# A change to a kernel

A Trainium2 kernel in raw Bass. Each change is traced through the code before it is run; then its result is given, and at the end why.

## The inputs

The reference program's inputs, by name, type and shape:

~~~text
x: float32 [6250, 128]
src: int32 [100000]
dst: int32 [100000]
edge_attr_32: float32 [100000, 32]
edge_weight: float32 [100000]
L0_gnn_W1: float32 [128, 128]
L0_gnn_b1: float32 [128]
L0_gnn_W2: float32 [128, 1]
L0_gnn_b2: float32 [1]
L0_gnn_W4: float32 [128, 128]
L0_gnn_b4: float32 [128]
L1_gnn_W0: float32 [128, 128]
L1_gnn_b0: float32 [128]
L1_gnn_W1: float32 [128, 128]
L1_gnn_b1: float32 [128]
L1_gnn_attention: float32 [2, 4, 32]
L1_gnn_scale: float32 [2, 4, 32]
L1_gnn_offset: float32 [2, 4, 32]
L2_gnn_Wq: float32 [128, 128]
L2_gnn_bq: float32 [128]
L2_gnn_Wk: float32 [128, 128]
L2_gnn_bk: float32 [128]
L2_gnn_Wv: float32 [128, 128]
L2_gnn_bv: float32 [128]
L2_gnn_We: float32 [32, 8]
L2_gnn_be: float32 [8]
L2_gnn_Wo: float32 [128, 128]
L2_gnn_bo: float32 [128]
L2_gnn_ln1_g: float32 [128]
L2_gnn_ln1_b: float32 [128]
L2_gnn_W1: float32 [128, 512]
L2_gnn_b1: float32 [512]
L2_gnn_W2: float32 [512, 128]
L2_gnn_b2: float32 [128]
L2_gnn_ln2_g: float32 [128]
L2_gnn_ln2_b: float32 [128]
L3_gnn_W1: float32 [128, 128]
L3_gnn_a_src1: float32 [4, 32]
L3_gnn_a_dst1: float32 [4, 32]
L3_gnn_b1: float32 [128]
L3_gnn_W2: float32 [128, 128]
L3_gnn_a_src2: float32 [4, 32]
L3_gnn_a_dst2: float32 [4, 32]
L3_gnn_b2: float32 [128]
~~~

## The kernel

This version passes the check below. Parts that the changes do not touch are left out, as marked.

~~~python
import concourse.bass as bass
from concourse import mybir
from contextlib import ExitStack
F32 = mybir.dt.float32
I32 = mybir.dt.int32
BF16 = mybir.dt.bfloat16
ALU = mybir.AluOpType
ACT = mybir.ActivationFunctionType
AX = mybir.AxisListType
N = 6250
E = 100000
D = 128
P = 128
CH = 784
EP = P * CH
B = 14
NG = CH // B
IT = NG // 2
NB = 49
NP = NB * P
KB = 7
KG = NB // KB
LASTV = E - (P - 1) * CH
ROWS = N - (NB - 1) * P
BIG = 1e30
BQ = EP // P
NS = 4
M0 = 14
ZS = 3
# ... lines 30 to 35 stand in the diff
GW = [256, 136, 264, 136, 136]
VO = [128, 0, 128, 0, 0]
SW = [129, 136, 144, 136, 136]
ZW = [ROW, ROW, ROW, 4, 4]
GMAX, SMAX = max(GW), max(SW)
BIAS = ["L0_gnn_b1", "L0_gnn_W2", "L0_gnn_b4", "L1_gnn_b0", "L1_gnn_b1", "att", "scale0", "scale1",
        "offset0", "offset1", "L2_gnn_bq", "L2_gnn_bk", "L2_gnn_bv", "L2_gnn_bo", "L2_gnn_b2", "L2_gnn_ln1_g",
        "L2_gnn_ln1_b", "L2_gnn_ln2_g", "L2_gnn_ln2_b", "L3_gnn_b1", "L3_gnn_b2",
        "L3_gnn_a_src1", "L3_gnn_a_dst1", "L3_gnn_a_src2", "L3_gnn_a_dst2"]
class Steps:
    def __init__(self, sem, start=0):
        self.sem, self.count = sem, start
    def add(self, by=1):
        self.count += by
    def value(self):
        return self.count
def build(nc, a, out):
    with ExitStack() as ctx:
        def sb(name, shape, dt=F32):
            return ctx.enter_context(nc.sbuf_tensor(name, shape, dt))
        def sem(name):
            return ctx.enter_context(nc.semaphore(name))
        def dram(name, shape, dt=F32):
            return nc.dram_tensor(name, shape, dt, kind="Internal").ap()
        table = {p: dram(f"table{p}", [NP, GW[p]]) for p in TURN}
        dst_table = [dram(f"dst_table{p}", [NP, ZW[p]]) for p in range(5)]
        spread_wide = dram("spread_wide", [EP, ROW])
        spread_slim = dram("spread_slim", [EP, 4])
        spread = [spread_wide, spread_wide, spread_wide, spread_slim, spread_slim]
        states_by_width = {w: dram(f"states{w}", [EP + 1, w]) for w in sorted(set(SW))}
        states = [states_by_width[w] for w in SW]
        attr_tail = dram("attr_tail", [CH, 32])
        ends = dram("ends", [NP, 1])
        ends_src = dram("ends_src", [NP, 1])
        low_rows = dram("low_rows", [CH, P], BF16)
        by_src = dram("by_src", [EP, ITEM])
        rows = sb("rows", [P, 2 * B * GMAX])
        dstf = sb("dstf", [P, 2, B, ROW])
        sums = sb("sums", [P, 2 * B * SMAX])
        msg = sb("msg", [P, B * max(FW)])
# ... lines 76 to 82 stand in the diff
        place = sb("place", [P, 2, B], I32)
        spot = sb("spot", [P, B])
        ew = sb("ew", [P, CH])
        bias = sb("bias", [P, len(BIAS), D])
        ident = sb("ident", [P, P])
        ones = sb("ones", [P, P])
        onesb = sb("onesb", [P, P], BF16)
        bias3 = sb("bias3", [P, 2 * D], BF16)
        bias3f = sb("bias3f", [P, 2 * D], BF16)
        lncol = sb("lncol", [P, 2])
        chains = [sb(f"chain{k}", [P, P]) for k in range(2)]
        fars = [sb(f"far{k}", [P, P]) for k in range(2)]
        WA = [sb(f"WA{p}", [P, 256 if p < 3 else 136]) for p in range(5)]
        Wv = sb("Wv", [P, D])
        Wo = sb("Wo", [P, D])
        W1 = sb("W1", [P, 4 * D])
        W2 = sb("W2", [P, 4, D])
        Web = sb("Web", [P, 32])
        beb = sb("beb", [P, 8])
        b2b = sb("b2b", [P, 1])
# ... lines 103 to 109 stand in the diff
        fm = sb("fm", [P, 8 * (B + 1)])
        mx = sb("mx", [P, 8 * (B + 1)])
        df = sb("df", [P, 8 * (B + 1)])
        wt = sb("wt", [P, 2, B])
        nidx = sb("nidx", [P, 3, NB + KB], I32)
        indeg = sb("indeg", [P, NB])
        small = sb("small", [P, 12, 56])
        fixi = sb("fixi", [P, 4], I32)
        fixr = sb("fixr", [P, SMAX])
        fixm = sb("fixm", [P, 4, 8])
        fixk = sb("fixk", [P, 16])
        zrow = sb("zrow", [P, ROW])
        chunkf = sb("chunkf", [P, 3])
        firstk = chunkf[:, 2:3]
        stage = rows[:, 0:KB * GMAX]
        first_stage = [stage, rows[:, KB * (GMAX + P):KB * (GMAX + 3 * P)]]
        nrows = [sums[:, k * KB * SMAX:(k + 1) * KB * SMAX] for k in range(NS)]
        o = KB * GMAX
        xT = rows[:, o:o + KB * P]
        t1 = rows[:, o + KB * P:o + 2 * KB * P].rearrange("p (b d) -> p b d", d=P)
        t2 = rows[:, o + 2 * KB * P:o + 3 * KB * P].rearrange("p (b d) -> p b d", d=P)
        o += 3 * KB * P
        zsts = [rows[:, o + k * KB * ROW:o + (k + 1) * KB * ROW] for k in range(ZS)]
        slim_at = 4 * KB * P
        x1s = [t2, rows[:, o:o + KB * P].rearrange("p (b d) -> p b d", d=P)]
        yq = rows[:, o + KB * P:o + 2 * KB * P].rearrange("p (b d) -> p b d", d=P)
        mixed = [t1, yq]
        f3 = msg[:, 0:KB * D].rearrange("p (b d) -> p b d", d=D)
# ... lines 138 to 146 left out
        def hot(tile, at, w):
            half = B * w // 2
            return tile[:, at:at + half].bitcast(BF16).rearrange("p (b w) -> p b w", b=B)
        def hot_turned(tile, at, w):
            half = B * w // 2
            return tile[:, at:at + half].bitcast(BF16).rearrange("p (w b) -> p w b", b=B)
        dsti = ebuf[:, 0:CH].bitcast(I32)
        dstF = ebuf[:, CH:2 * CH]
        coli = ebuf[:, 2 * CH:2 * CH + P].bitcast(I32)
        nodei = ebuf[:, 2 * CH + P:2 * CH + P + NB].bitcast(I32)
# ... lines 157 to 174 left out
        highi = dflat[:, 0:CH].bitcast(I32)
# ... lines 176 to 180 left out
        lowT = msg[0:LB, 0:7 * P // 2].bitcast(BF16).rearrange("r (b c) -> r b c", b=7)
        zeros = sums[:, 0:B * ROW]
        dhotL = [hot_turned(rows, s * ntile // 2, P) for s in range(2)]
        dhotH = [hot_turned(rows, ntile + s * (B * NB // 2), NB) for s in range(2)]
        o = ntile + B * NB
        dlowb = rows[:, o:o + CH // 2].bitcast(BF16)
        dhighb = rows[:, o + CH // 2:o + CH].bitcast(BF16)
        o += CH
        dcnt = rows[:, o:o + NB]
        dincl = rows[:, o + 64:o + 64 + NB]
        begf = rows[:, o + 128:o + 128 + NB]
        dends = rows[:, o + 192:o + 192 + NB]
        dhas = rows[:, o + 256:o + 256 + NB]
        dscr = rows[:, o + 320:o + 320 + NB]
# ... lines 195 to 199 left out
        parts3f = [rows[:, o + k * D:o + (k + 1) * D].bitcast(BF16) for k in range(3)]
        rest3f = rows[:, o + 3 * D:o + 5 * D]
        outer = dflat[:, 512:512 + 2 * ITEM].rearrange("p (e k) -> p e k", k=ITEM)
        cslast = [outer[:, e, ITEM - 1:ITEM] for e in range(2)]
        hotL = [hot_turned(rows, s * ntile // 2, P) for s in range(2)]
        same = [hot(rows, ntile + s * ntile // 2, P) for s in range(2)]
        hotH = [hot_turned(rows, 2 * ntile + s * (B * NB // 2), NB) for s in range(2)]
        o = 2 * ntile + B * NB
        picked = rows[:, o:o + B * NB].rearrange("p (b w) -> p b w", w=NB)
        o += B * NB
        lows = [hot(msg, s * ntile // 2, P) for s in range(2)]
# ... lines 211 to 215 left out
        srows = [rows[:, k * (B + 1) * ITEM:(k + 1) * (B + 1) * ITEM].rearrange("p (b k) -> p b k", k=ITEM) for k in range(3)]
        attrT = rows[:, 3 * (B + 1) * ITEM:3 * (B + 1) * ITEM + 512]
        exqs = [rows[:, 6760 + k * 64:6760 + k * 64 + 4 * (B + 1)] for k in range(2)]
# ... lines 219 to 228 left out
        chain_gate = rows[:, 5120:5120 + (B + 1) * 132]
# ... lines 230 to 252 left out
        src_in = sem("src_in")
# ... lines 254 to 303 left out
        sort_out = [sem(f"sort_out{s}") for s in range(2)]
        built = sem("built")
        prefix_done = sem("prefix_done")
        cell_ready = sem("cell_ready")
        ranks_done = sem("ranks_done")
        gate_ready = sem("gate_ready")
        msg_ready = sem("msg_ready")
        hold_step = sem("hold_step")
        acc_step = sem("acc_step")
        firstsrc_ready = sem("firstsrc_ready")
        ends1_ready = sem("ends1_ready")
        ends1_T = sem("ends1_T")
        ends1_copied = sem("ends1_copied")
        ends1_saved = sem("ends1_saved")
        first1_end = sem("first1_end")
        diag1_ready = sem("diag1_ready")
        diag1_done = sem("diag1_done")
        order_open = sem("order_open")
        order_ready = sem("order_ready")
# ... lines 323 to 329 stand in the diff
        dst_used = sem("dst_used")
        attr_landed = [sem(f"attr_landed{s}") for s in range(2)]
        attr_turned = sem("attr_turned")
        attr_copied = sem("attr_copied")
        ebias_done = sem("ebias_done")
        ebias_kept = sem("ebias_kept")
        scores_ready = sem("scores_ready")
        weights_ready = sem("weights_ready")
        sums_ready = sem("sums_ready")
        sums_saved = [sem(f"sums_saved{s}") for s in range(2)]
        st_diag = sem("st_diag")
        st_max = sem("st_max")
        st_diff = sem("st_diff")
        st_exp = sem("st_exp")
        st_turn = sem("st_turn")
        st_copy = sem("st_copy")
        st_carry = sem("st_carry")
        fix_in = sem("fix_in")
        fix_pair = sem("fix_pair")
# ... lines 349 to 371 left out
        n_kept = sem("n_kept")
# ... lines 373 to 377 left out
        n_ff2 = sem("n_ff2")
        ff2_read = sem("ff2_read")
        tab_saved = sem("tab_saved")
        dtab_saved = sem("dtab_saved")
        scattered = [sem(f"scattered{k}") for k in range(ZS)]
        zfirst_in = sem("zfirst_in")
        slim_in = sem("slim_in")
        outp = sem("outp")
        def bb(name):
            return BIAS.index(name)
        def grp(it):
            return bass.ds(it * KB, KB)
        def zslot(ph, g):
            if ph < 3:
                return zsts[g % ZS]
            return dflat[:, slim_at + g % ZS * KB * 4:slim_at + (g % ZS + 1) * KB * 4]
        def nrow_at(ph, g):
            turns = -(-(KG - g % NS) // NS)
            return 16 * KB * ((ph - 1) * turns + g // NS + 1)
# ... lines 397 to 402 stand in the diff
        block = ctx.enter_context(nc.Block())
        XS = [1, 1, 1, 3, 1, 0]
        MSG_PARTS = [1, 5, 9, 13]
        @block.sync
        def _(sp):
            for q, by in ((rows_used, 2), (sums_saved[0], 16), (sums_saved[1], 16),
                          (dst_used, 2), (attr_turned, 2), (attr_copied, 1), (ebias_done, 1), (ebias_kept, 1),
                          (dhist_used, 2), (built, 2)):
                sp.sem_inc(q, by)
            def chunks(tile, name, done):
                flat = a[name]
                for lo, hi in SPLIT:
                    sp.dma_start(tile[lo:hi, 0:CH], flat[lo * CH:hi * CH].rearrange("(p c) -> p c", c=CH)).then_inc(done, 16)
                sp.dma_start(tile[P - 1:P, 0:LASTV], flat[(P - 1) * CH:E].rearrange("(p c) -> p c", p=1)).then_inc(done, 16)
            n = [0]
            def load_bias(how, name):
                how(bias[:, bb(name), :], a[name].rearrange("(o d) -> o d", o=1).to_broadcast([P, D]))
            def load(dst_ap, src_ap):
                sp.dma_start(dst_ap, src_ap).then_inc(loaded, 16)
                n[0] += 1
            def load_rest():
                for name in BIAS:
                    if name not in ("L0_gnn_b1", "L0_gnn_b4"):
                        load_bias(load, name)
                load(beb[:, :], a["L2_gnn_be"].rearrange("(o d) -> o d", o=1).to_broadcast([P, 8]))
                load(b2b[:, :], a["L0_gnn_b2"].rearrange("(o d) -> o d", o=1).to_broadcast([P, 1]))
                load(b1c[:, :], a["L2_gnn_b1"])
                load(lncol[:, 0:1], a["L2_gnn_ln1_g"].rearrange("(p o) -> p o", o=1))
                load(lncol[:, 1:2], a["L2_gnn_ln1_b"].rearrange("(p o) -> p o", o=1))
                load(WA[1][:, 0:D], a["L1_gnn_W0"])
                load(WA[1][:, D:2 * D], a["L1_gnn_W1"])
                load(WA[2][:, 0:D], a["L2_gnn_Wq"])
                load(WA[2][:, D:2 * D], a["L2_gnn_Wk"])
                load(WA[3][:, 0:D], a["L3_gnn_W1"])
                load(WA[4][:, 0:D], a["L3_gnn_W2"])
                load(Wv[:, :], a["L2_gnn_Wv"])
                load(Wo[:, :], a["L2_gnn_Wo"])
                load(W1[:, :], a["L2_gnn_W1"])
                load(W2[:, :, :], a["L2_gnn_W2"].rearrange("(c p) n -> p c n", p=P))
                for k in range(4):
                    load(Web[32 * k:32 * k + 32, 8 * k:8 * k + 8], a["L2_gnn_We"])
# ... lines 444 to 447 left out
            chunks(src, "src", src_in)
# ... lines 449 to 462 left out
            sp.wait_ge(ends_copied, 1)
            sp.dma_start(ends.rearrange("(b p) o -> b (p o)", p=P), endT).then_inc(ends_saved, 16)
            low_all = low_rows.rearrange("r c -> (r c)").rearrange("(o n) -> o n", o=1)
            by_chunk = by_src.rearrange("(p c) k -> p c k", c=CH)
            def low_digits(g):
                sp.wait_ge(built, g + 1)
                sp.dma_start(lows[g % 2].rearrange("p b c -> p (b c)"),
                             low_all[:, g * ntile:(g + 1) * ntile].to_broadcast([P, ntile])).then_inc(low_landed[g % 2], 16)
            def sorted_rows(g):
                if g >= 3:
                    sp.wait_ge(sorted_used, g - 2)
                    sp.wait_ge(tail_scaled, g - 2)
                lo = g * B - int(g > 0)
                sp.dma_start(srows[g % 3][:, int(g == 0):B + 1, :].rearrange("p b k -> p (b k)"),
                             by_chunk[:, lo:(g + 1) * B, :].rearrange("p b k -> p (b k)")).then_inc(sorted_landed[g % 3], 16)
            def edge_features(g):
                s = g % 2
                sp.wait_ge(attr_turned, g + 1)
                at = bass.ds(g * (B * 32), B * 32)
# ... lines 482 to 487 stand in the diff
                        sp.wait_ge(n_stage, KG * ph + g + 1)
                        if ph != 1:
                            sp.dma_start(table[ph].rearrange("(b p) w -> p b w", p=P)[:, grp(g), :],
                                         stage[:, 0:KB * GW[ph]].rearrange("p (b w) -> p b w", b=KB)).then_inc(tab_saved, 16)
                        sp.dma_start(dst_table[ph].rearrange("(b p) w -> p b w", p=P)[:, grp(g), :],
                                     zslot(ph, g)[:, 0:KB * ZW[ph]].rearrange("p (b w) -> p b w", b=KB)).then_inc(dtab_saved, 16)
                else:
                    for g in range(KG - 1):
                        sp.wait_ge(n_stage, KG * ph + g + 1)
                        sp.dma_start(out[0:(NB - 1) * P, :].rearrange("(b p) w -> p b w", p=P)[:, grp(g), :],
                                     X[:, grp(g), :]).then_inc(outp, 16)
                    sp.wait_ge(n_stage, KG * 6)
                    sp.dma_start(out[(NB - KB) * P:(NB - 1) * P, :].rearrange("(b p) w -> p b w", p=P),
                                 X[:, NB - KB:NB - 1, :]).then_inc(outp, 16)
                    sp.dma_start(out[(NB - 1) * P:N, :], X[0:ROWS, NB - 1, :]).then_inc(outp, 16)
                    sp.wait_ge(outp, 16 * (KG + 1))
                    continue
                if ph == 0:
                    sp.wait_ge(lowT_copied, 1)
                    sp.dma_start(low_rows.rearrange("(b r) c -> r b c", r=LB), lowT).then_inc(low_saved, 16)
                    sp.wait_ge(consts, 1)
                    load_rest()
                if ph == 1:
                    sp.wait_ge(low_saved, 16)
                    sp.wait_ge(sort_open, 1)
                    low_digits(0)
                view = spread[ph].rearrange("(p c) d -> p c d", c=CH)
                for g in range(KG - ZS, KG):
                    sp.wait_ge(scattered[g % ZS], scattered_at(ph, g))
                if ph == 0:
# ... lines 518 to 523 stand in the diff
                        sp.dma_start(dstf[:, g % 2, :, :].rearrange("p b d -> p (b d)"),
                                     view[:, g * B:(g + 1) * B, :].rearrange("p b d -> p (b d)")).then_inc(dst_landed[g % 2], 16)
                        if ph == 1 and g < NG - 1:
                            low_digits(g + 1)
                if ph == 0:
                    sp.wait_ge(ends1_copied, 1)
                    sp.dma_start(ends_src.rearrange("(b p) o -> b (p o)", p=P), endT).then_inc(ends1_saved, 16)
                if ph == 1:
                    for s in range(2):
                        sp.wait_ge(sort_out[s], 16 * B * IT)
                    sp.dma_start(outer[:, 0, :], by_chunk[:, 0, :]).then_inc(keys_in, 16)
                    sp.dma_start(outer[:, 1, :], by_chunk[:, CH - 1, :]).then_inc(keys_in, 16)
                    for g in range(3):
                        sorted_rows(g)
                    sp.wait_ge(attr_ready, 32)
                    edge_features(0)
                    edge_features(1)
                    for g in range(2, NG):
                        if g + 1 < NG:
                            sorted_rows(g + 1)
                        edge_features(g)
        @block.gpsimd
        def _(pool):
            pool.memset(dsti, N).then_inc(zero_tile, 1)
            pool.wait_ge(zero_tile, 1)
            pool.memset(src[:, :], N).then_inc(zero_tile, 1)
# ... lines 550 to 566 left out
            def scatter_edges():
                for g in range(NG):
# ... lines 569 to 571 left out
                    for j in range(B):
                        pool.indirect_dma_start(by_src[:, :], bass.IndirectOffsetOnAxis(ap=place[:, s, j:j + 1], axis=0),
                                                payload[:, s, j, :], None).then_inc(sort_out[s], 16)
            def gather_sums(ph, g):
# ... lines 576 to 579 left out
                for b in range(KB):
                    k = g * KB + b
                    pool.indirect_dma_start(nrows[g % NS][:, b * w:(b + 1) * w], None, states[ph - 1][:, :],
                                            bass.IndirectOffsetOnAxis(ap=nidx[:, order, k:k + 1], axis=0)).then_inc(nrow_in[g % NS], 16)
            def spread_rows(ph, g):
                pool.wait_ge(n_stage, KG * ph + g + 1)
                for b in range(KB):
                    k = g * KB + b
                    pool.indirect_dma_start(spread[ph][:, :], bass.IndirectOffsetOnAxis(ap=nidx[:, 1, k:k + 1], axis=0),
                                            zslot(ph, g)[:, b * ZW[ph]:(b + 1) * ZW[ph]], None,
                                            bounds_check=EP - 1, oob_is_err=False).then_inc(scattered[g % ZS], 16)
            for ph in range(6):
# ... lines 592 to 602 left out
                if ph == 5:
                    continue
                if ph == 0:
                    pool.wait_ge(first_ready, 1)
                    pool.wait_ge(ends_saved, 16)
                    pool.indirect_dma_start(firstk[:, 0:1], None, ends[:, :],
                                            bass.IndirectOffsetOnAxis(ap=fixi[:, 1:2], axis=0)).then_inc(first_end, 16)
# ... lines 610 to 613 left out
                    pool.wait_ge(dtab_saved, 16 * KG * ph)
                pool.indirect_dma_start(zrow[:, 0:ZW[ph]], None, dst_table[ph][:, :],
                                        bass.IndirectOffsetOnAxis(ap=fixi[:, 0:1], axis=0)).then_inc(zfirst_in, 16)
                def spreads_landed():
                    for g in range(KG - ZS, KG):
                        pool.wait_ge(scattered[g % ZS], scattered_at(ph, g))
                if ph == 1:
                    spreads_landed()
                    scatter_edges()
                    pool.wait_ge(firstsrc_ready, 1)
                    pool.wait_ge(ends1_saved, 16)
                    pool.indirect_dma_start(firstk[:, 0:1], None, ends_src[:, :],
                                            bass.IndirectOffsetOnAxis(ap=fixi[:, 2:3], axis=0)).then_inc(first1_end, 16)
                    pool.wait_ge(order_ready, 1)
                    for k in range(3):
                        pool.wait_ge(pass_saved[k], 16 * -(-(NG - k) // 3))
                else:
                    if ph == 0:
                        for k in range(2):
# ... lines 633 to 649 stand in the diff
                k = 2 if ph == 1 else 1
                pool.indirect_dma_start(fixr[:, 0:SW[ph]], None, states[ph][:, :],
                                        bass.IndirectOffsetOnAxis(ap=fixi[:, k:k + 1], axis=0)).then_inc(fix_in, 16)
                pool.wait_ge(fix_ready, ph + 1)
                pool.indirect_dma_start(states[ph][:, :], bass.IndirectOffsetOnAxis(ap=fixi[:, k:k + 1], axis=0),
                                        fixr[:, 0:SW[ph]], None).then_inc(fix_out, 16)
                pool.wait_ge(fix_out, 16 * (ph + 1))
        @block.tensor
        def _(pe):
            def turn(blocks, src_of):
                for b in range(blocks):
                    last = pe.transpose(psT[:, b * P:(b + 1) * P], src_of(b), ident[:, :])
                return last
            pe.wait_ge(pool_const, 8)
            pe.wait_ge(consts, 1)
            pe.matmul(dcells, ident[:, :], zrow[:, 0:NB], start=True, stop=True)
            pe.matmul(cells, ident[:, :], zrow[:, 0:NB], start=True, stop=True)
            for g in range(NG):
                s = g % 2
# ... lines 669 to 716 left out
            def rank_edges():
                pe.wait_ge(built, 3)
                prefixes(0)
                for g in range(NG):
                    s = g % 2
                    pe.wait_ge(cell_ready, g + 1)
                    for lo, hi, at in RANKS:
                        for j in range(lo, hi):
                            t = psA[:, at + (j - lo) * NB:at + (j - lo + 1) * NB]
# ... lines 726 to 734 left out
            for ph in range(5):
# ... lines 736 to 819 left out
                if ph == 1:
# ... lines 821 to 825 left out
                    for it in range(IT):
                        for s in range(2):
                            g = it * 2 + s
                            pe.wait_ge(attr_landed[s], it * 48 + 48)
# ... lines 830 to 844 left out
                if ph == 0:
                    pe.matmul(psX[:, 0:F], chains[0][:, :], last[:, 0:F], start=True, stop=True).then_inc(st_carry, 1)
                    source_bases()
                    continue
# ... lines 849 to 862 left out
        def _(act):
# ... lines 864 to 876 left out
            def save_first_tables(g):
                act.wait_ge(n_stage, g + 1)
                act.dma_start(table[0].rearrange("(b p) w -> p b w", p=P)[:, grp(g), :],
                              first_stage[g % 2][:, 0:KB * GW[0]].rearrange("p (b w) -> p b w", b=KB)).then_inc(tab_first[g % 2], 16)
# ... lines 881 to 883 left out
            act.activation(endT, psX[0:NB, 128:128 + P], ACT.Copy).then_inc(ends_copied, 1)
            def low_digits():
                act.wait_ge(lowT_done, 1)
                act.activation(lowT[:, 0:4, :].rearrange("r b c -> r (b c)"), psT[0:LB, 0:512], ACT.Copy)
                act.activation(lowT[:, 4:7, :].rearrange("r b c -> r (b c)"), psT[0:LB, 512:7 * P], ACT.Copy).then_inc(lowT_copied, 1)
            def source_ends():
                act.wait_ge(ends1_T, 1)
                act.wait_ge(ends_saved, 16)
                act.activation(endT, psT[0:NB, 0:P], ACT.Copy).then_inc(ends1_copied, 1)
            def payloads():
                act.wait_ge(ones_ready, 1)
                act.wait_ge(ew_in, 48)
                act.wait_ge(src_in, 48)
                for g in range(NG):
# ... lines 898 to 901 left out
                    act.activation(payload[:, s, :, 0:ROW].rearrange("p b (h d) -> p b h d", d=33)[:, :, :, 0:32],
                                   heldS[:, :, 0:D].rearrange("p b (h d) -> p b h d", d=32), ACT.Copy)
                    act.activation(payload[:, s, :, ROW:ROW + 4], heldS[:, :, D:ROW], ACT.Copy).then_inc(held_copied, 1)
                    act.activation(payload[:, s, :, ITEM - 2], ew[:, ce], ACT.Copy)
                    act.activation(payload[:, s, :, ITEM - 1], src[:, ce], ACT.Copy).then_inc(payload_ready, 1)
            def sorted_pass():
# ... lines 908 to 911 left out
                def scale_tail(g):
                    act.wait_ge(weighed, g + 1)
                    for j in range(AR, B):
                        for h in range(4):
                            w = h * (B + 1) + j + 1
                            m = act.activation(psA[:, msg_at[j] + 33 * h:msg_at[j] + 33 * (h + 1)], srows[g % 3][:, j + 1, 33 * h:33 * (h + 1)],
                                               ACT.Copy, scale=exqs[g % 2][:, w:w + 1])
                    m.then_inc(tail_scaled, 1)
                exponentials(0)
                for g in range(NG):
                    scale_tail(g)
                    act.wait_ge(attr_turned, g + 3)
                    act.activation(attrT[:, 0:3 * P], psT[:, 0:3 * P], ACT.Copy)
                    act.activation(attrT[0:64, 3 * P:4 * P], psT[0:64, 3 * P:4 * P], ACT.Copy).then_inc(attr_copied, 1)
# ... lines 926 to 934 left out
            for ph in range(6):
                def turned(how=ACT.Copy):
# ... lines 937 to 963 left out
                def evict(g):
# ... lines 965 to 972 left out
                    act.activation(msg[:, 0:KB * D].rearrange("p (b d) -> p b d", d=D), mm256[:, :, 0:D], ACT.Relu).then_inc(n_evict, 1)
# ... lines 974 to 978 left out
                def features(g):
# ... lines 980 to 986 left out
                    if ph == 4:
# ... lines 988 to 991 left out
                        act.activation(aux[:, grp(g), 0:D], mm256[:, :, 0:D], ACT.Copy).then_inc(own_kept, 1)
# ... lines 993 to 1000 left out
                    if ph in (1, 2):
                        act.activation(X[:, grp(g), :], fresh[g % 2] if ph == 2 else t1[:, :, 0:D], ACT.Copy).then_inc(n_kept, 1)
                def keep(g):
                    turned()
                    act.activation(X[:, grp(g), :], yqs[g % 2], ACT.Copy).then_inc(n_kept, 1)
# ... lines 1006 to 1023 left out
                    outer_second(KG - 1)
                    keep(KG - 1)
                if ph in (4, 5):
                    exponentials(0)
                for g in range(KG if ph != 3 else 0):
                    features(g)
                    if ph == 0 and g:
                        save_first_tables(g - 1)
                    if ph == 1 and g:
                        root(1, 28, 1)
                    if ph == 1:
                        evict(g)
                if ph == 0:
                    save_first_tables(KG - 1)
                if ph == 1:
                    root(1, 28, 1)
                if ph == 5:
                    normed(KG - 1)
                    continue
                H, d1, F, W = HEADS[ph], HD1[ph], FW[ph], SW[ph]
# ... lines 1044 to 1053 stand in the diff
                if ph >= 3:
                    act.wait_ge(n_stage, KG * (ph + 1))
                    act.wait_ge(n_kept, 3 * KG)
                    chain_gates(0)
                for it in range(IT if ph != 1 else 0):
                    for s in range(2):
                        g = it * 2 + s
                        act.wait_ge(scores_ready, g + (1 + ph * NG))
                        if ph == 0:
                            act.activation(ex[:, s * B:(s + 1) * B], ex[:, s * B:(s + 1) * B], ACT.Exp, scale=-1.0, bias=b2b[:, 0:1]).then_inc(gate_ready, 1)
                            act.wait_ge(weights_ready, g + 1)
                            for j in range(B):
                                at = (s * B + j) * GW[0] + D
                                m = act.activation(gated[:, j * D:(j + 1) * D], rows[:, at:at + D], ACT.Copy, scale=wt[:, s, j:j + 1])
                                if j in MSG_PARTS[:-1]:
                                    m.then_inc(msg_ready, 1)
                            m.then_inc(rows_used, 1)
                        else:
                            n = H * (B + 1)
                            act.activation((chain_exq if ph >= 3 else exq)[:, 0:n], df[:, 0:n], ACT.Exp).then_inc(weights_ready, 1)
                            act.wait_ge(sums_saved[s], it * 16 + (16 + 16 * IT * TURN[ph]))
                            mx3, sc3, nf3 = (t[:, 0:n].rearrange("p (h b) -> p h b", h=H) for t in (mx, sc, nf))
                            S3 = sums[:, s * B * W:(s + 1) * B * W].rearrange("p (b w) -> p b w", b=B)
                            m = act.activation(S3[:, :, F:F + H].rearrange("p b h -> p h b"), mx3[:, :, 1:B + 1], ACT.Copy)
                            if g < NG - 1:
                                act.activation(sc3[:, :, 0], mx3[:, :, B], ACT.Copy)
# ... lines 1080 to 1087 stand in the diff
                            if g < NG - 1:
                                chain_gates(g + 1)
                            act.wait_ge(states_turned, g + 1 + (ph - 3) * NG)
                        if ph:
                            act.wait_ge(next_ready, g + 1 + TURN[ph] * NG - NG)
                        act.dma_start(states[ph][0:EP, :].rearrange("(p c) w -> p c w", c=CH)[:, bass.ds(g * B, B), :].rearrange("p b w -> p (b w)"),
                                      sums[:, s * B * W:(s + 1) * B * W]).then_inc(sums_saved[s], 16)
                if ph == 0:
                    source_ends()
                    continue
                act.wait_ge(st_diff, ph)
                act.activation(dflat[:, 1024:1024 + H * P], dflat[:, 1024:1024 + H * P], ACT.Exp).then_inc(st_exp, 1)
                act.wait_ge(st_turn, ph)
                for k in range(H // 4):
                    m = act.activation(dflat[:, 2048 + k * 512:2048 + (k + 1) * 512], psM[:, 2 + k, :], ACT.Copy)
                m.then_inc(st_copy, 1)
                act.wait_ge(fix_pair, ph)
                act.activation(fixm[:, 2:4, 0:H], fixm[:, 0:2, 0:H], ACT.Exp).then_inc(fix_exp, 1)
        @block.vector
        def _(dve):
# ... lines 1108 to 1121 left out
            def ts(o_, a_, s1, op0, s2=None, op1=None):
                if op1 is None:
# ... lines 1124 to 1173 left out
            def source_digits():
                dve.wait_ge(src_in, 48)
                link(ts(highi, src[:, 0:CH], 7, ALU.arith_shift_right))
                link(dve.tensor_copy(highf, highi))
                link(dve.tensor_copy(keyf, src[:, 0:CH]))
# ... lines 1179 to 1245 left out
            def hold_row(holds, g, j):
                if j:
                    dve.wait_ge(hold_step, holds.value())
                elif g:
                    dve.wait_ge(held_copied, g)
                    dve.wait_ge(dst_landed[g % 2], 16 + 16 * IT + 16 * (g // 2))
# ... lines 1252 to 1272 left out
            def place_edges(holds, g):
# ... lines 1274 to 1282 left out
                for k, (lo, hi, at) in enumerate(RANKS):
                    m = tt(picked[:, lo:hi, :], psA[:, at:at + (hi - lo) * NB].rearrange("p (b w) -> p b w", w=NB),
# ... lines 1285 to 1302 left out
            def sort_edges():
# ... lines 1304 to 1314 left out
                dve.wait_ge(dst_landed[0], 16 + 16 * IT)
# ... lines 1316 to 1347 left out
            kp = Steps(n_kept)
# ... lines 1349 to 1378 left out
            def norm(t, tmp, h, o_, last=None):
# ... lines 1380 to 1388 left out
                if last is None:
# ... lines 1390 to 1525 left out
            for ph in range(6):
                if ph < 5:
                    st4 = stage[:, 0:KB * GW[ph]].rearrange("p (b w) -> p b w", b=KB)
# ... lines 1529 to 1531 left out
                    elif ph == 2:
                        link(dve.memset(h4(st4[:, :, D:GW[2]], 8)[:, :, :, 16:17], 1.0))
# ... lines 1534 to 1551 left out
                def outer_first(g):
                    y = yqs[g % 2]
                    dve.wait_ge(x1_ready, g + 1)
                    dve.wait_ge(n_kept, kp.value() - min(g, 1))
# ... lines 1556 to 1567 left out
                    link(ts(r.bitcast(I32), v.bitcast(I32), 1, ALU.arith_shift_right))
                    link(ts(r.bitcast(I32), r.bitcast(I32), -1.0, ALU.mult, float(0x5f3759df), ALU.add))
# ... lines 1570 to 1592 left out
                def features(g, first=False):
                    Xg = X[:, grp(g), :]
                    Ag = aux[:, grp(g), 0:D]
                    if ph == 2 and not first:
                        if g >= 2:
                            dve.wait_ge(n_t, tn.value() - 1)
                            dve.wait_ge(n_kept, kp.value() - 1)
                    elif not first and ph < 5:
                        dve.wait_ge(n_t, tn.value())
                    if ph == 1 and not first or ph in (2, 4) and first:
                        dve.wait_ge(n_kept, kp.value())
# ... lines 1604 to 1652 left out
                def tables(g):
# ... lines 1654 to 1656 left out
                    if ph == 0:
                        st4 = first_stage[g % 2][:, 0:KB * GW[0]].rearrange("p (b w) -> p b w", b=KB)
                        if g >= 2:
                            dve.wait_ge(tab_first[g % 2], 16 * (g // 2))
                    else:
                        st4 = stage[:, 0:KB * GW[ph]].rearrange("p (b w) -> p b w", b=KB)
                        if g and ph != 1:
                            dve.wait_ge(tab_saved, 16 * (KG * (TURN[ph] - 1) + g))
# ... lines 1665 to 1690 left out
                    if ph == 2:
                        link(tt(st4[:, :, 0:D], m1, bcol("L2_gnn_bq"), ALU.add))
                        link(tt(h4(st4[:, :, D:GW[2]], 8)[:, :, :, 0:16], h4(mmX, 8), h4(bcol("L2_gnn_bv"), 8), ALU.add))
# ... lines 1694 to 1741 left out
                if ph == 5:
                    take_spread()
                    continue
# ... lines 1745 to 1773 left out
                if ph != 1:
                    for s in range(2):
                        dve.wait_ge(sums_saved[s], 16 + 16 * IT * TURN[ph])
                    link(dve.memset(sums[:, (2 * B - 1) * W:2 * B * W], 0.0))
                    if ph >= 3:
                        dve.wait_ge(n_kept, kp.value())
# ... lines 1780 to 1785 left out
                ru = Steps(rows_used, 2 + NG * TURN.get(ph, 0))
# ... lines 1787 to 1803 left out
                    if j < B - 1:
                        m.then_inc(hold_step, 1)
                        holds.add()
                    else:
                        m.then_inc(dst_used, 1)
                        du.add()
                def turned_messages(g, G3, Sp):
                    eq = hb(chain_exq)
                    by_feature = chain_msg.rearrange("p (h d b) -> p h d b", h=H, b=B + 1)
                    dve.wait_ge(weights_ready, g + (1 + NG * ph))
                    if g:
                        dve.wait_ge(states_turned, g + (ph - 3) * NG)
                    note(tt(by_feature[:, :, :, 0], Sp[:, 0:F].rearrange("p (h d) -> p h d", h=H), eq[:, :, 0].unsqueeze(2).to_broadcast([P, H, d1]), ALU.mult))
                    dve.wait_ge(gates_ready, g + 1 + (ph - 3) * NG)
                    tell(tt(by_feature[:, :, :, 1:B + 1].rearrange("p h d b -> p b h d"), h4(G3[:, :, 0:F], H),
                            eq[:, :, 1:B + 1].rearrange("p h b -> p b h").unsqueeze(3).to_broadcast([P, B, H, d1]), ALU.mult), ru)
                    dve.wait_ge(dve_step, st.value())
                    tell(dve.tensor_tensor_scan(chain_msg, chain_gate, chain_msg, 0.0, ALU.mult, ALU.add), su)
                def turn(it, last):
# ... lines 1823 to 1833 stand in the diff
                            link(stt(G1, G1, 0.0, w2p.unsqueeze(1).to_broadcast([P, B, D]), ALU.max, ALU.mult))
                            if g >= M0:
                                mark_sources(g)
                            tell(red(ex[:, s * B:(s + 1) * B], G1), sr)
                            dve.wait_ge(gate_ready, g + 1)
                            link(ts(wt[:, s, :], ex[:, s * B:(s + 1) * B], 1.0, ALU.add))
                            tell(dve.reciprocal(wt[:, s, :], wt[:, s, :]), wr)
                            dve.wait_ge(sums_saved[s], it * 16 + 16)
                            note(dve.tensor_tensor_scan(S3[:, :, D], same_chain(g), wt[:, s, :], Sp[:, D:D + 1], ALU.mult, ALU.add))
                        else:
                            s3 = hb(sc)[:, :, 1:B + 1]
                            if ph == 2:
                                link(tt(G3[:, :, 0:D], G3[:, :, 0:D], held, ALU.mult))
                                link(red(s3.rearrange("p h b -> p b h"), h4(G3[:, :, 0:D], 8)))
                                link(stt(s3, s3, 0.25, e3[:, :, ce], ALU.mult, ALU.add))
                            if ph >= 3:
                                link(tt(s3, G3[:, :, 132:136].rearrange("p b h -> p h b"), e3[:, 0:4, ce], ALU.add))
                                link(stt(s3, s3, 0.2, s3, ALU.mult, ALU.max))
                            if g:
                                dve.wait_ge(next_ready, g + (TURN[ph] - 1) * NG)
# ... lines 1854 to 1856 left out
                            if ph >= 3:
                                turned_messages(g, G3, Sp)
                                continue
                            dve.wait_ge(sums_saved[s], it * 16 + (16 + 16 * IT * TURN[ph]))
# ... lines 1861 to 1864 left out
                            tell(tt(msgp[:, 0:B * F].rearrange("p (b h d) -> p b h d", b=B, h=H), h4(G3[:, :, V:V + F], H),
                                    e3x.rearrange("p h b -> p b h").unsqueeze(3).to_broadcast([P, B, H, d1]), ALU.mult), ru)
                            dve.wait_ge(dve_step, st.value())
                        if wide and ahead:
                            nxt = (it + s) * 16 + (16 + 16 * IT * ph)
                            dve.wait_ge(dst_landed[1 - s], nxt)
                        for j in range(B):
                            if ph == 0 and j in [0] + [k + 1 for k in MSG_PARTS[:-1]]:
# ... lines 1873 to 1875 left out
                                else:
                                    dve.wait_ge(rows_used, g + 3)
# ... lines 1878 to 1897 left out
                if ph != 1:
# ... lines 1899 to 1901 left out
                    if wide:
                        dve.wait_ge(dst_landed[0], 16 + 16 * IT * ph)
# ... lines 1904 to 1907 left out
                    for it in range(IT):
                        turn(it, it == IT - 1)
# ... lines 1910 to 1915 left out
                if ph == 0:
# ... lines 1917 to 1921 left out
                    continue
                if ph >= 3:
                    dve.wait_ge(states_turned, (ph - 2) * NG)
                if ph > 1:
                    dve.wait_ge(next_ready, TURN[ph] * NG)
# ... lines 1927 to 1943 left out
                link(tt(hd(msg[:, 0:F]), hd(psX[:, 0:F]), fixm[:, 3, 0:H].unsqueeze(2).to_broadcast([P, H, d1]), ALU.mult))
                link(tt(hd(fixr[:, 0:F]), hd(fixr[:, 0:F]), fixm[:, 2, 0:H].unsqueeze(2).to_broadcast([P, H, d1]), ALU.mult))
                link(tt(fixr[:, 0:F], fixr[:, 0:F], msg[:, 0:F], ALU.add))
                dve.tensor_copy(fixr[:, F:F + H], fixk[:, 8:8 + H]).then_inc(fix_ready, 1)
                dve.wait_ge(fix_ready, ph + 1)
_IN = ["x", "src", "dst", "edge_attr_32", "edge_weight", "L0_gnn_W1", "L0_gnn_b1", "L0_gnn_W2", "L0_gnn_b2",
# ... lines 1950 to 1979 left out
~~~

## The check

Each version is built for the chip and then run in the instruction-level simulator with its race detector on. The run must end, and the outputs must be finite and agree with the reference within bounds. A version can fail by a data race, a semaphore race, a deadlock, NaN or inf, wrong values, a read of memory that it has not written, or a refusal by the build. The simulator fills memory that was never written with NaN and refuses most reads of bytes that still belong to an earlier tile. The race detector takes semaphore waits and drains, with what follows from them, as order. Queue order serves between TensorE's matmuls and transposes, except in the row-tile case below; on another engine it does not order a compute instruction's write after an earlier compute instruction's read, whatever the distance. It also counts as data races, when nothing orders them, two engines on one PSUM bank and 32-partition quadrant, reads included; two matmuls from different row tiles of one tiling mode into one bank and quadrant; and two Pool instructions in which different Q7 cores both read or both write the same 16 partitions, the cores being counted from each operand's start partition. A wait on an engine's compute instruction covers its earlier compute instructions. Most reads of SBUF or PSUM bytes last written under another tensor's name are refused, padding included.

## Change 1, to the kernel above

~~~diff
--- before.py
+++ after.py
@@ -30,6 +30,7 @@
 ROW = 132
 ITEM = 138
 TURN = {0: 0, 2: 1, 3: 2, 4: 3}
+SIDE = {3: 54, 4: 54}
 HEADS = [1, 4, 8, 4, 4]
 HD1 = [129, 33, 17, 33, 33]
 FW = [h * d for h, d in zip(HEADS, HD1)]
@@ -76,7 +77,7 @@
         ebuf = sb("ebuf", [P, 8 * CH])
         X = sb("X", [P, NB, D])
         aux = sb("aux", [P, NB, 136])
-        src = sb("src", [P, CH + 2 * B], I32)
+        src = sb("src", [P, CH], I32)
         cont = sb("cont", [P, CH])
         digits = sb("digits", [P, CH])
         colf = sb("colf", [P, P])
@@ -103,7 +104,6 @@
         b1c = sb("b1c", [P, 4])
         eps = sb("eps", [P, 2])
         attr = sb("attr", [P, 2, B * 32])
-        idx = sb("idx", [P, 2, B], I32)
         cg = sb("cg", [P, 2, B])
         nf = sb("nf", [P, 8 * (B + 1) + 1])
         sc = sb("sc", [P, 8 * (B + 1)])
@@ -323,7 +323,7 @@
         low_landed = [sem(f"low_landed{s}") for s in range(2)]
         empty_rows = sem("empty_rows")
         dve_step = sem("dve_step")
-        idx_staged = sem("idx_staged")
+        side_landed = {p: sem(f"side_landed{p}") for p in SIDE}
         rows_landed = [sem(f"rows_landed{s}") for s in range(2)]
         rows_used = sem("rows_used")
         dst_landed = [sem(f"dst_landed{s}") for s in range(2)]
@@ -397,6 +397,23 @@
         def scattered_at(ph, g):
             turns = -(-(KG - g % ZS) // ZS)
             return 16 * KB * (ph * turns + g // ZS + 1)
+        def row_slot(ph, g):
+            side = SIDE.get(ph, NG)
+            return None if g == side else (g - int(g > side)) % 2
+        def slot_turns(ph, s, g=NG):
+            return sum(row_slot(ph, k) == s for k in range(g))
+        def landed_at(ph, g):
+            s = row_slot(ph, g)
+            before = sum(slot_turns(q, s) for q in TURN if q < ph)
+            return 16 * B * (before + slot_turns(ph, s, g) + 1)
+        def free_at(ph, g):
+            s = row_slot(ph, g)
+            users = [k for k in range(g) if row_slot(ph, k) == s]
+            return 2 + TURN[ph] * NG + (users[-1] + 1 if users else 0)
+        def turn_rows(ph, g):
+            s = row_slot(ph, g)
+            tile = msg[:, 0:B * GW[ph]] if s is None else rows[:, s * B * GW[ph]:(s + 1) * B * GW[ph]]
+            return tile.rearrange("p (b w) -> p b w", b=B)
         FIRST_LOADS = 6
         LOADS = len(BIAS) - 2 + 5 + 10 + 4
         SPLIT = [(0, 112), (112, P - 1)]
@@ -482,6 +499,17 @@
                 for lo, hi in SPLIT:
                     sp.dma_start(attr[lo:hi, s, :], a["edge_attr_32"][lo * CH:hi * CH, :].rearrange("(p c) d -> p (c d)", c=CH)[:, at]).then_inc(attr_landed[s], 16)
                 sp.dma_start(attr[P - 1:P, s, :], attr_tail.rearrange("(p c) d -> p (c d)", p=1)[:, at]).then_inc(attr_landed[s], 16)
+            numbers_of = [sp.alloc_register(f"side_row{j}") for j in range(B)]
+            def side_rows(ph):
+                w, at = GW[ph], SIDE[ph] * B
+                sp.wait_ge(src_in, 48)
+                sp.wait_ge(tab_saved, 16 * KG * TURN[ph])
+                sp.wait_ge(n_kept, 3 * KG)
+                for p in range(P):
+                    sp.load(numbers_of, src[p:p + 1, at:at + B])
+                    for j in range(B):
+                        node = sp.snap(numbers_of[j])
+                        sp.dma_start(msg[p:p + 1, j * w:(j + 1) * w], table[ph][bass.ds(node, 1), :]).then_inc(side_landed[ph], 16)
             for ph in range(6):
                 if ph < 5:
                     for g in range(KG if ph else 0):
@@ -518,6 +546,7 @@
                     sp.wait_ge(diag_done, 1)
                 if ZW[ph] == 4:
                     sp.dma_start(dflat[:, 0:CH * 4], view.rearrange("p c d -> p (c d)")).then_inc(slim_in, 16)
+                    side_rows(ph)
                 if ZW[ph] == ROW:
                     for g in range(NG):
                         sp.wait_ge(dst_used, g + 1 + ph * NG)
@@ -633,17 +662,20 @@
                             pool.wait_ge(tab_first[k], 16 * -(-(KG - k) // 2))
                     else:
                         pool.wait_ge(tab_saved, 16 * KG * TURN[ph])
-                    for it in range(IT):
-                        for s in range(2):
-                            g = it * 2 + s
-                            pool.wait_ge(idx_staged, g + (1 + TURN[ph] * (NG + 2)))
-                            pool.wait_ge(rows_used, g + (1 + TURN[ph] * NG))
-                            if g == 1 and ph < 3:
-                                spreads_landed()
-                            for j in range(B):
-                                at = (s * B + j) * GW[ph]
-                                pool.indirect_dma_start(rows[:, at:at + GW[ph]], None, table[ph][:, :],
-                                                        bass.IndirectOffsetOnAxis(ap=idx[:, s, j:j + 1], axis=0)).then_inc(rows_landed[s], 16)
+                    pool.wait_ge(src_in, 48)
+                    if ph:
+                        pool.wait_ge(n_kept, (2 if ph == 2 else 3) * KG)
+                    for g in range(NG):
+                        s = row_slot(ph, g)
+                        if s is None:
+                            continue
+                        pool.wait_ge(rows_used, free_at(ph, g))
+                        if g == 1 and ph < 3:
+                            spreads_landed()
+                        for j in range(B):
+                            at = (s * B + j) * GW[ph]
+                            pool.indirect_dma_start(rows[:, at:at + GW[ph]], None, table[ph][:, :],
+                                                    bass.IndirectOffsetOnAxis(ap=src[:, g * B + j:g * B + j + 1], axis=0)).then_inc(rows_landed[s], 16)
                     for s in range(2):
                         pool.wait_ge(sums_saved[s], 16 + 16 * IT * (TURN[ph] + 1))
                     pool.wait_ge(fix1_ready, 1)
@@ -1044,10 +1076,6 @@
                 if ph == 1:
                     payloads()
                     sorted_pass()
-                else:
-                    act.wait_ge(rows_used, 2 + TURN[ph] * NG)
-                    for s in range(2):
-                        act.activation(idx[:, s, :], src[:, s * B:(s + 1) * B], ACT.Copy).then_inc(idx_staged, 1)
                 def chain_gates(g):
                     act.activation(chain_gate.rearrange("p (f b) -> p f b", b=B + 1)[:, :, 1:B + 1],
                                    cont[:, g * B:(g + 1) * B].unsqueeze(1).to_broadcast([P, F, B]), ACT.Copy).then_inc(gates_ready, 1)
@@ -1080,8 +1108,6 @@
                                 m = act.activation(nf3[:, :, 1:B + 1], cont[:, (g + 1) * B:(g + 2) * B].unsqueeze(1).to_broadcast([P, H, B]),
                                                    ACT.Copy, scale=BIG, bias=-BIG)
                             m.then_inc(next_ready, 1)
-                        act.wait_ge(rows_used, g + (3 + TURN[ph] * NG))
-                        act.activation(idx[:, s, :], src[:, bass.ds((g + 2) * B, B)], ACT.Copy).then_inc(idx_staged, 1)
                         act.wait_ge(sums_ready, g + (1 + ph * NG))
                         if ph >= 3:
                             act.activation(S3[:, :, 0:F], chain_msg.rearrange("p (f b) -> p b f", b=B + 1)[:, 1:B + 1, :], ACT.Copy).then_inc(states_turned, 1)
@@ -1823,11 +1849,14 @@
                     for s in range(2):
                         g = it * 2 + s
                         ahead = not (last and s)
-                        G3 = rows[:, s * B * GW[ph]:(s + 1) * B * GW[ph]].rearrange("p (b w) -> p b w", b=B)
+                        G3 = turn_rows(ph, g)
                         S3 = sums[:, s * B * W:(s + 1) * B * W].rearrange("p (b w) -> p b w", b=B)
                         Sp = sums[:, ((2 - s) * B - 1) * W:(2 - s) * B * W]
                         ce = bass.ds(g * B, B)
-                        dve.wait_ge(rows_landed[s], it * (16 * B) + (16 * B + TURN[ph] * IT * 16 * B))
+                        if row_slot(ph, g) is None:
+                            dve.wait_ge(side_landed[ph], 16 * B * P)
+                        else:
+                            dve.wait_ge(rows_landed[row_slot(ph, g)], landed_at(ph, g))
                         if ph == 0:
                             G1 = G3[:, :, 0:D]
                             link(tt(G1, held, G1, ALU.subtract))
~~~

### Trace

1. Hunks in order:
 - `SIDE` names group 54 of phases 3 and 4.
 - `src` shrinks from 812 to 784 columns.
 - Tile `idx` goes.
 - Semaphore `idx_staged` goes; `side_landed[3]` and `side_landed[4]` come.
 - Helpers `row_slot`, `slot_turns`, `landed_at`, `free_at` and `turn_rows` set `rows` slots and counts.
 - SP gets 14 registers and `side_rows`, which fills `msg` row by row from `table[ph]`.
 - `side_rows(ph)` follows the `slim_in` DMA.
 - The Pool gather loop reads offsets from `src` and waits `src_in`, `n_kept` and `free_at`.
 - ACT loses its first staging, with a `rows_used` wait.
 - ACT loses its per-group staging, with a second `rows_used` wait.
 - DVE takes `G3` from `turn_rows` and picks its landing wait by slot.

2. Slots. For phases 0 and 2, `side` is NG = 56 and g never equals it, so slots are g % 2. For phases 3 and 4, g = 0..53 gives g % 2, 54 gives None, and 55 gives (55-1) % 2 = 0. Slot 0 has 28 users, slot 1 has 27. Pool places its writes at `(s * B + j) * GW[ph]`, and `turn_rows` views the same columns. DVE keeps `s` = 1 for the `sums` slot of group 55; only the row slot moved. Address and reader agree.

3. Landing counts.
 - Phase 0, g = 0: 16·14·1 = 224; g = 55: 28·224, as Pool's increments give.
 - Phase 2, g = 0: `before` is 28, so 29·224.
 - Phase 3, g = 52: slot 0 has 26 earlier users, so (56+26+1)·224. g = 55: (56+27+1)·224 = 18816.
 - Phase 4, slot 1, g = 1: 28+28+27 = 83 before, so 84·224; Pool has added 83 groups by then.
 The last value on slot 0 is 112·224 = 25088. Each `side_landed` reaches 16·14·128 = 28672 and is waited once, at that full value. No partial count is used.

4. Can two groups' increments mix on one landing semaphore? Group 2 of phase 3 waits `rows_used` ≥ 2+112+1 = 115, met after group 0 is consumed. Group 55 waits 2+112+53 = 167, met after group 52. DVE had to pass the landing wait of that earlier group before it raised `rows_used`, so the increments stay apart. Group 54 raises `rows_used` as well, through the `ru` in `turned_messages`, so a phase still adds 56 and the base `2 + TURN[ph] * NG` holds. Pool's gather for group 55 needs nothing of group 54, so no cycle arises there.

5. Offsets from `src`. Is it written before Pool and SP read it? Pool's memset precedes the three loads, which make `src_in` 48, and both readers wait 48. Column 55·14+13 = 783 is the last, inside 784. The removed staging was the printed reader that went to columns 784..811; the other printed reads use 0:CH or g < 56. Unset nodes hold N = 6250, below NP = 6272, so each table index is in range. The offset operand is still an I32 [P, 1] column.

6. What order did `idx_staged` give Pool besides the index? It put the gathers behind ACT's node work. In phase 2 ACT reads `t1` or `fresh` in `rows` for X, then increments `n_kept`. The new wait is 2·KG = 14, the counts of phases 1 and 2. In phase 3 `keep` adds seven more, so 21; phase 4 asks 21, the figure ACT itself awaits for both phases. Stage reads by DMA are closed by `tab_saved` or, in phase 0, by both `tab_first` semaphores. These follow `n_stage`, so DVE's earlier work is covered. Spread sources in `rows` begin at 1848+2688 = 4536; slot 0 of phase 2 ends at 3696, and `spreads_landed()` still stands before group 1.

7. Removed ACT waits. In phase 0 the `rows_used` wait at g+3 also made ACT await its own `gated` writes. Could the next group's overwrite them unordered? DVE waits `rows_used, g + 3` before the last messages, then sends `sums_ready`, which ACT awaits before leaving group g. The order survives. In phases 2 to 4, `sums_ready` follows DVE's row-consuming instruction. In phases 3 and 4 `chain_gates(g + 1)` stands after `sums_ready`, hence after the scan that read the gate. At a phase start the gates wait `n_stage, KG * (ph + 1)`, past the former phase's DVE reads.

8. The new contents of `msg`. Width is B·max(FW) = 14·136 = 1904 and a side group needs 14·136 = 1904: an exact fit. The view at `b * 136` matches the DMA's `j * w`. All 128 partitions and 14 items are written, 1792 rows in all, so no NaN is left. Row shapes are [1, 136] on both sides.

9. Who else touches `msg` while SP writes? Phase 1 uses (`lows`, `evict`) precede the later `n_stage` chain. The `f3` consumers fall in node work; SP has waited all `n_stage` of the phase, `tab_saved` 16·7·TURN and `n_kept` 21. In phase 4 the phase 3 fix-up writes `msg[:, 0:F]` on DVE, before any DVE `n_stage` of phase 4. In phases 3 and 4 `turned_messages` writes `chain_msg`, 132·15 = 1980 columns wide, which cannot lie wholly in 1904-column `msg`. Where `chain_msg` and `chain_exq` lie is in omitted lines; a partial alias cannot be checked.

10. After the side group, can DVE's fix-up write of `msg` race with the group 54 read? The scan's `sums_ready` follows that read, ACT awaits it before its copy to `sums`, and DVE waits `states_turned` (ph-2)·NG and `next_ready` before the fix-up. That wait closes the write after read.

11. SP progress. In phase 3, `side_rows` waits 16·7·2 on `tab_saved`: phases 2 and 3 contribute seven each. Phase 4 waits 16·7·3. SP's own stores feed it and are already issued. SP has no per-group DMA in phases 3 and 4, so nobody depends on it during the turns except group 54. No deadlock.

12. Registers. `sp.load` fills fourteen from a [1, 14] slice of I32; `snap` is taken after each load, so a DMA does not use a stale value. Fourteen registers stay named, while 128·14 snaps per phase are short-lived. The Trainium skill does not say how many registers SP has or whether snaps are recycled; this is a residual build risk. `bass.ds(node, 1)` on a DRAM row is a plain HWDGE copy, with no cast and one descriptor run of 544 bytes. `table[ph]` is written only in its own phase and its stores are awaited.

13. Weighing. No printed line gives a certain failure. The ranked residues are register exhaustion by `snap`, then a hidden alias on `msg`. The riskiest new access is SP's write of `msg` against node work and the phase 3 fix-up; `sp.wait_ge(tab_saved, 16 * KG * TURN[ph])` together with `sp.wait_ge(n_kept, 3 * KG)` closes it, and `side_landed` closes the read. The forecast is that the version passes.

Verdict before the run: it passes the check (chance of passing: 72 in 100).

### Result

The version passed the check. It also gave the right result on a Trainium2 chip.

## Why change 1 passed

A near version failed with a data race:

~~~text
RaceCondition: Single-core race (core 0)
WRITE(rows) without proper synchronization with prior op READ(rows) which is Activation instruction #2239, but this WRITE is only synchronized with Activation instructions through #2238. The current op is SDMA packets on SWDGE queue 0 (qPoolDynamic) engines 0,1,2,3,4,5,6,7,8,9,10,11,12,13,14,15 (#1832 on engine 0).
Prior Instruction I-50030 : ACT Activation out=[dt.float32@X_set+5376:[[6272, 128], [1, 896]]] in=[dt.float32@rows_set+2744:[[7392, 128], [1, 896]], 0, 1, 0] func=ActivationFunctionType.Copy  update:S[n_kept]++1
[cut]
~~~

From that version to this one:

~~~diff
--- before.py
+++ after.py
@@ -664,4 +664,6 @@
                         pool.wait_ge(tab_saved, 16 * KG * TURN[ph])
                     pool.wait_ge(src_in, 48)
+                    if ph:
+                        pool.wait_ge(n_kept, (2 if ph == 2 else 3) * KG)
                     for g in range(NG):
                         s = row_slot(ph, g)
~~~

The easiest place to break was the order that the index staging gave for free. In the kernel before the change, ACT ran `act.activation(idx[:, s, :], src[:, s * B:(s + 1) * B], ACT.Copy)` after its node work, and Pool waited `idx_staged` before any gather into `rows`. With that removed, `tab_saved` covers the stage stores but not ACT's last copies out of `rows`. The line that restores the order is `pool.wait_ge(n_kept, (2 if ph == 2 else 3) * KG)`: 14 in phase 2, 21 in phases 3 and 4.

The near version differs only by that wait and its `if ph:`. Its message names the ACT read: `rows_set+2744` is 1848+896, the start of `t1`. The output `X_set+5376` is 6·896, the last node group, and the instruction updates `n_kept`. The writer is a DMA on the Pool queue, ordered only through Activation #2238, one short of #2239. It is likely phase 2, group 0, item 10, since columns 2640 to 2903 of that gather cover 2744; the message does not print the phase. The deciding rule is the check's: semaphore waits and drains, with what follows from them, order two engines. The message shows this pair had none.

SP's fetch into `msg` in phases 3 and 4 does not rest on this Pool wait: `side_rows` has its own `sp.wait_ge(n_kept, 3 * KG)`, which the near version kept. A version without that one is not run.

The trace in hindsight. Step 6 decided it: it asked what else `idx_staged` ordered and closed this with `n_kept` at 14 and 21. One wording there is loose: "In phase 2 ACT reads `t1` or `fresh`". The code has `fresh[g % 2] if ph == 2 else t1[:, :, 0:D]`, so phase 2 reads under the name `fresh` and phase 1 under `t1`. Where `fresh` lies is in omitted lines; if the read in the message is phase 2's, `fresh[0]` starts at the columns of `t1`. The order argument stands. The recounted values 18816, 25088, 28672, 115 and 167 hold.

Steps 9 and 12 left doubts on omitted lines or unknown builder limits. The pass settles that the build accepts the SP registers and snaps, and that the detector finds no race on `msg`. The chip run gave the right result, which alone proves no order. Step 6's count of seven from `keep` in phase 3 also rested partly on omitted lines.

To carry over. When a staging copy and its semaphore are removed because the consumer can read the source directly, list what the staging engine did before that copy in the buffers the consumer overwrites, and check that a remaining or new wait covers its last read and its last write there.
